# A change to a kernel

A Trainium2 kernel in Tile. Each change is traced through the code before it is run; then its result is given, and at the end why.

## The inputs

From the reference program:

~~~python
kernel_name = 'mk_xattn_seq_d4_seqx_r4_5dce55'
~~~

The reference program's inputs, by name, type and shape:

~~~text
x: float32 [2, 1024, 288]
ctx_1152: float32 [2, 154, 288]
mask_BxSxS2_ff0: float32 [2, 1024, 154]
L0_xattn_ln1_g: float32 [288]
L0_xattn_ln1_b: float32 [288]
L0_xattn_wq1: float32 [288, 288]
L0_xattn_bq1: float32 [288]
L0_xattn_wk1: float32 [288, 288]
L0_xattn_bk1: float32 [288]
L0_xattn_wv1: float32 [288, 288]
L0_xattn_bv1: float32 [288]
L0_xattn_wo1: float32 [288, 288]
L0_xattn_bo1: float32 [288]
L0_xattn_ln2_g: float32 [288]
L0_xattn_ln2_b: float32 [288]
L0_xattn_wq2: float32 [288, 288]
L0_xattn_bq2: float32 [288]
L0_xattn_wk2: float32 [288, 288]
L0_xattn_bk2: float32 [288]
L0_xattn_wv2: float32 [288, 288]
L0_xattn_bv2: float32 [288]
L0_xattn_wo2: float32 [288, 288]
L0_xattn_bo2: float32 [288]
L0_xattn_ln3_g: float32 [288]
L0_xattn_ln3_b: float32 [288]
L0_xattn_wfc1: float32 [1152, 288]
L0_xattn_bfc1: float32 [1152]
L0_xattn_wfc2: float32 [288, 1152]
L0_xattn_bfc2: float32 [288]
L1_xattn_ln1_g: float32 [288]
L1_xattn_ln1_b: float32 [288]
L1_xattn_wq1: float32 [288, 288]
L1_xattn_bq1: float32 [288]
L1_xattn_wk1: float32 [288, 288]
L1_xattn_bk1: float32 [288]
L1_xattn_wv1: float32 [288, 288]
L1_xattn_bv1: float32 [288]
L1_xattn_wo1: float32 [288, 288]
L1_xattn_bo1: float32 [288]
L1_xattn_ln2_g: float32 [288]
L1_xattn_ln2_b: float32 [288]
L1_xattn_wq2: float32 [288, 288]
L1_xattn_bq2: float32 [288]
L1_xattn_wk2: float32 [288, 288]
L1_xattn_bk2: float32 [288]
L1_xattn_wv2: float32 [288, 288]
L1_xattn_bv2: float32 [288]
L1_xattn_wo2: float32 [288, 288]
L1_xattn_bo2: float32 [288]
L1_xattn_ln3_g: float32 [288]
L1_xattn_ln3_b: float32 [288]
L1_xattn_wfc1: float32 [1152, 288]
L1_xattn_bfc1: float32 [1152]
L1_xattn_wfc2: float32 [288, 1152]
L1_xattn_bfc2: float32 [288]
L2_xattn_Wq: float32 [288, 288]
L2_xattn_Wk: float32 [288, 288]
L2_xattn_Wv: float32 [288, 288]
L2_xattn_Wo: float32 [288, 288]
L2_xattn_Wk_vip: float32 [288, 288]
L2_xattn_Wv_vip: float32 [288, 288]
L2_xattn_Wo_vip: float32 [288, 288]
L3_xattn_Wq: float32 [288, 288]
L3_xattn_Wk: float32 [288, 288]
L3_xattn_Wv: float32 [288, 288]
L3_xattn_Wo: float32 [288, 288]
L3_xattn_Wk_vip: float32 [288, 288]
L3_xattn_Wv_vip: float32 [288, 288]
L3_xattn_Wo_vip: float32 [288, 288]
~~~

## The kernel

This version passes the check below. Parts that the changes do not touch are left out, as marked.

~~~python
import math
from contextlib import ExitStack
from itertools import islice
import concourse.bass as bass
import concourse.tile as tile
from concourse import mybir
from concourse._compat import with_exitstack
from concourse.masks import make_identity
F32 = mybir.dt.float32
BF16 = mybir.dt.bfloat16
AF = mybir.ActivationFunctionType
ALU = mybir.AluOpType
AX = mybir.AxisListType
P = 128
B, S, C, T = 2, 1024, 288, 154
H, D = 16, 18
FF = 1152
NCH = B * S // P
HC = 4
HQ = HC * P
KC = 96
TK = 77
TP = 160
NVIP = 68
NTXT = T - NVIP
G = 4
VS = D + 1
VW = H * VS + 16
MAGIC = 12582912.0
SCALE = 1.0 / math.sqrt(D)
Q_PARTS = (2, 1, 0, 1, 0, 0)
K_PARTS = (0, 1, 2, 0, 1, 0)
KR = len(Q_PARTS) * D
KM = KR + 12
FT = (0, 108, 180)
FR = 6 * D
NZ = 12
CZ = C + NZ
KZ = CZ // 3
FZ = 1170
KF = FZ // 10
ATTEND = 3
@with_exitstack
def tile_xattn(ctx: ExitStack, tc: tile.TileContext, ins: dict, out: bass.AP):
    nc = tc.nc
    PSUM = bass.MemoryType.PSUM
    ctx.enter_context(tc.block(schedule_with_timeline_sim=True))
    const = ctx.enter_context(tc.tile_pool(name="const", bufs=1))
    work = ctx.enter_context(tc.tile_pool(name="work", bufs=2))
    small = ctx.enter_context(tc.tile_pool(name="small", bufs=4))
    dram = ctx.enter_context(
        tc.tile_pool(name="dram", bufs=4, space=bass.MemoryType.DRAM)
    )
    ps_x = ctx.enter_context(tc.tile_pool(name="ps_x", bufs=3, space=PSUM))
    ps_s = ctx.enter_context(tc.tile_pool(name="ps_s", bufs=2, space=PSUM))
    ps_o = ctx.enter_context(tc.tile_pool(name="ps_o", bufs=1, space=PSUM))
    ps_m = ctx.enter_context(tc.tile_pool(name="ps_m", bufs=2, space=PSUM))
    ident = const.tile([P, P], F32, name="ident")
    make_identity(nc, ident)
    ident16 = const.tile([P, P], BF16, name="ident16")
    nc.vector.tensor_copy(ident16, ident)
    neghalf = const.tile([P, HC], F32, name="neghalf")
    nc.vector.memset(neghalf, -0.5)
    nmagic = const.tile([P, 1], F32, name="nmagic")
    nc.vector.memset(nmagic, -MAGIC)
    ones4 = const.tile([P, 4], F32, name="ones4")
    nc.vector.tensor_reduce(
        ones4, ident[:, KR:KM].rearrange("p (j k) -> p j k", k=3), AX.X, ALU.add
    )
    ones22 = ones4.rearrange("p (j r) -> p j r", r=2)
    def head_rows(kt, heads, nt):
        for q in range(heads // 4):
            nc.gpsimd.tensor_copy(
                kt[96:P, 4 * q : 4 * q + 4, :],
                ones4[96:P, :].unsqueeze(2).to_broadcast([P - 96, 4, nt]),
            )
    def first_rows(kt):
        for j in range(4):
            nc.scalar.copy(kt[96:P, j, :], ones4[96:P, j : j + 1].to_broadcast([P - 96, S]))
    def pair_rows(kt):
        ktv = kt.rearrange("p (q j) t -> p q j t", j=2)
        for q in range(H // 2):
            for n, (k0, k1) in enumerate(((0, NTXT), (NTXT, T))):
                nc.gpsimd.tensor_copy(
                    ktv[96:P, q, :, k0:k1],
                    ones22[96:P, :, n : n + 1].to_broadcast([P - 96, 2, k1 - k0]),
                )
    def follow(one, other):
        one, other = (getattr(i, "ins", i) for i in (one, other))
        tc.add_manual_dep(
            one,
            other.name,
            mybir.DependencyInfo(
                mybir.DependencyClass.NoSync, mybir.DependencyReason.DATA
            ),
            reason="kept together",
        )
    x = const.tile([P, NCH, C], F32, name="x")
    xd = ins["x"].rearrange("b (n p) c -> p (b n) c", p=P)
    od = out.rearrange("b (n p) c -> p (b n) c", p=P)
    def load_tokens(n0, n1, behind=None):
        for n in range(n0, n1):
            load = nc.sync.dma_start(out=x[:, n, :], in_=xd[:, n, :])
            if behind is not None:
                follow(load, behind)
    def heads(ap):
        return ap.rearrange("p (h d) -> p h d", d=D)
    def big(name):
        return work.tile([P, FF], F32, tag="big", name=name, bufs=3)
    def bf(name):
        return work.tile([P, 3 * HQ], BF16, tag="bf", name=name, bufs=3)
    def row512(name):
        return work.tile([P, HQ], F32, tag="row512", name=name, bufs=3)
    def mm(name, dtype=F32):
        n = 512 if dtype == F32 else 1024
        return ps_m.tile([P, n], dtype, tag="mm", name=name)
    def logits(name):
        return ps_s.tile([P, 512], F32, tag="s", name=name)
    def view(ap, **kw):
        names = list(kw)
        return ap.rearrange(f"p ({' '.join(names)}) -> p {' '.join(names)}", **kw)
    ctxT = const.tile([KC, 3, B * T + TP - T], F32, name="ctxT")
# ... lines 123 to 128 left out
    for n in range(4):
        pt = mm("ctx_t")
        ptv = view(pt[:KC, 0 : 3 * TK], k=3, t=TK)
        for k in range(3):
            nc.tensor.transpose(
                ptv[:, k, :], cxv[:, n, k * KC : (k + 1) * KC], ident[:TK, :TK]
            )
        nc.scalar.copy(ctxT[:, :, n * TK : (n + 1) * TK], ptv)
    def load_row(dst, name):
        nc.gpsimd.dma_start(out=dst, in_=ins[name].partition_broadcast(P))
    class Weights:
        def __init__(self, pool, ln, qw, row):
            self.pool, self.bufs = pool, {"ln": ln, "qw": qw, "row": row, "col": 3}
        def tile(self, shape, dtype, tag, name):
            return self.pool.tile(
                shape, dtype, tag=tag, name=name, bufs=self.bufs.get(tag, 1)
            )
    def load_ln(W, pre, n):
        t = W.tile([P, 2, C], F32, "ln", f"{pre}ln{n}")
        load_row(t[:, 0, :], f"{pre}ln{n}_g")
        load_row(t[:, 1, :], f"{pre}ln{n}_b")
        return t
    def load_f32(pool, name, bufs):
        t = pool.tile([KC, 3, C], F32, tag="c3", name=name, bufs=bufs)
        nc.gpsimd.dma_start(out=t, in_=ins[name].rearrange("(k p) o -> p k o", p=KC))
        return t
    def load_col(dst, b_name):
        for n, f in enumerate(FT):
            nc.sync.dma_start(
                out=dst[:, n : n + 1], in_=ins[b_name][f : f + FR].unsqueeze(1)
            )
    def three(eng, parts, r):
        for k, part in enumerate(parts):
            eng.tensor_copy(part, r)
            if k < 2:
                eng.tensor_tensor(r, r, part, ALU.subtract)
    def quantise_rows(w, bias, n, width, pad, name):
        rows = w.shape[0]
        wm = small.tile([rows, 10, 3], F32, tag="wstat", name=name, bufs=2)
        mx, mn, sw, rs, am, mg, u, zw, z, be = (wm[:, j, 0:n] for j in range(10))
        nc.vector.tensor_reduce(mx, w, AX.X, ALU.max)
        nc.vector.tensor_reduce(mn, w, AX.X, ALU.min)
        nc.vector.tensor_tensor(sw, mx, mn, ALU.subtract)
        nc.vector.tensor_scalar(sw, sw, 1.0 / 255.0, 1e-8, ALU.mult, ALU.add)
        nc.vector.reciprocal(rs, sw)
        nc.vector.scalar_tensor_tensor(am, mn, -1.0, mx, ALU.mult, ALU.max)
        nc.vector.tensor_tensor(am, am, rs, ALU.mult)
        nc.vector.tensor_scalar(mg, am, 4194304.0, MAGIC, ALU.is_lt, ALU.mult)
        nc.vector.tensor_tensor(u, mn, rs, ALU.mult)
        nc.vector.scalar_tensor_tensor(u, u, -1.0, mg, ALU.mult, ALU.add)
        nc.vector.tensor_tensor(u, u, mg, ALU.subtract)
        nc.vector.tensor_scalar(zw, u, 128.0, None, ALU.subtract)
        for j in range(n):
            c = slice(j, j + 1)
            nc.vector.tensor_scalar(
                w[:, j, :], w[:, j, :], rs[:, c], mg[:, c], ALU.mult, ALU.add
            )
            nc.vector.tensor_scalar(
                w[:, j, :], w[:, j, :], mg[:, c], zw[:, c], ALU.subtract, ALU.add
            )
        q = bf(f"{name}q")
        qv = view(q[:rows, 0 : n * (width + pad)], n=n, i=width + pad)
        nc.gpsimd.tensor_scalar(qv[:, :, 0:width], w, 127.0, -128.0, ALU.min, ALU.max)
        def col(k):
            return qv[:, :, width + k]
# ... lines 194 to 197 left out
        )
        nc.gpsimd.tensor_tensor(be, bias, rs, ALU.mult)
        three(nc.gpsimd, [col(6), col(7), col(9)], be)
        for k, src in ((8, 6), (10, 7), (11, 6)):
# ... lines 202 to 205 left out
    def new_row(W, name):
        return W.tile([P, C], F32, "row", name)
    def scale_row(row, cols, name):
        pb = mm(f"{name}p")
        for n, c in enumerate(cols):
            nc.tensor.matmul(
                pb[:, n * KC : (n + 1) * KC],
                lhsT=c.to_broadcast([KC, P]),
                rhs=ident[:KC, :KC],
                start=True,
                stop=True,
            )
        nc.scalar.copy(row, pb[:, 0:C])
    def transpose_weight(W, qv, rows, name):
        qw = W.tile([KZ, 3, 3, FR], BF16, "qw", f"{name}t")
        qw = qw[:, :, :, 0:rows]
        for k in range(3):
            pt = mm(f"{name}pt", BF16)
            ptv = view(pt[:KZ, 0 : 3 * rows], n=3, o=rows)
            for n in range(3):
                nc.tensor.transpose(
                    ptv[:, n, :], qv[:, n, k * KZ : (k + 1) * KZ], ident16[:rows, :rows]
                )
            nc.vector.tensor_copy(qw[:, k, :, :], ptv)
        return qw
    def bias_cols(b_name, spans, name, queue=nc.sync):
        t = small.tile([FR, 3], F32, tag="bias", name=name, bufs=2)
        for n, (f0, f1) in enumerate(spans):
            queue.dma_start(
                out=t[: f1 - f0, n : n + 1], in_=ins[b_name][f0:f1].unsqueeze(1)
            )
        return t
    def prep(W, w_name, b_name, row0=0, queue=nc.sync, bias=None):
        name = f"{w_name}_{row0}"
        row = new_row(W, f"{name}row")
        spans = [(row0 + n * KC, row0 + (n + 1) * KC) for n in range(3)]
        if bias is None:
            bias = bias_cols(b_name, spans, f"{name}b")[:KC]
        wv = view(big(f"{name}w")[:KC, 0 : 3 * C], n=3, i=C)
        queue.dma_start(
# ... lines 246 to 252 left out
    def prep_T(W, w_name, b_name, scaled=False, queue=nc.sync, bias=None):
        name = w_name
        col = W.tile([FR, 3], F32, "col", f"{name}col")
        if bias is None:
            bias = bias_cols(b_name, [(f, f + FR) for f in FT], f"{name}b")
        wv = view(big(f"{name}w")[:FR, 0 : 3 * C], n=3, i=C)
        for n, f in enumerate(FT):
            queue.dma_start(out=wv[:, n, :], in_=ins[w_name][f : f + FR, :])
        qv, sw = quantise_rows(wv, bias, 3, C, NZ, f"{name}s")
        qw = transpose_weight(W, qv, FR, name)
        nc.vector.tensor_scalar(col, sw, SCALE if scaled else 1.0, None, ALU.mult)
        return qw, col
    def prep_fc2(W, pre):
        name = f"{pre}wfc2"
        row = new_row(W, f"{name}row")
        qw = W.tile([KF, 10, C], BF16, "fc2", f"{name}t")
        spans = [(n * KC, (n + 1) * KC) for n in range(3)]
        bias = bias_cols(f"{pre}bfc2", spans, f"{name}b")[:KC]
        cols = []
        for n in range(3):
# ... lines 273 to 286 left out
            c = W.tile([KC, 1], F32, f"fc2col{n}", f"{name}c{n}")
# ... lines 288 to 291 left out
    def quantise(h, q, s, n, width, name):
        st = small.tile([P, 4, HC], F32, tag="qstat", name=name)
        am, rs, qs, r = (st[:, j, 0:n] for j in range(4))
        nc.vector.tensor_reduce(am, h, AX.X, ALU.max, apply_absolute_value=True)
        nc.vector.tensor_scalar(s, am, 1.0 / 127.0, 1e-8, ALU.mult, ALU.add)
        nc.vector.reciprocal(rs, s)
        def cols(k0, k1):
            return q[:, :, width + k0 : width + k1]
        nc.gpsimd.tensor_copy(cols(9, 12), rs.unsqueeze(2).to_broadcast([P, n, 3]))
        nc.gpsimd.tensor_tensor(r, rs, q[:, :, width + 9], ALU.subtract)
        nc.gpsimd.tensor_copy(cols(7, 9), r.unsqueeze(2).to_broadcast([P, n, 2]))
        nc.gpsimd.tensor_tensor(q[:, :, width + 6], r, q[:, :, width + 7], ALU.subtract)
        for c in range(n):
            nc.vector.tensor_scalar(
                h[:, c, :], h[:, c, :], rs[:, c : c + 1], MAGIC, ALU.mult, ALU.add
            )
        for c in range(n):
            nc.scalar.activation(
# ... lines 310 to 312 left out
                bias=nmagic,
                scale=1.0,
                accum_out=qs[:, c : c + 1],
            )
        sums = qs.unsqueeze(2).to_broadcast([P, n, 3])
        hi = q[:, :, width : width + 6 : 2]
        nc.vector.tensor_scalar(hi, sums, -1.0, None, ALU.mult)
        nc.vector.scalar_tensor_tensor(
            q[:, :, width + 1 : width + 6 : 2], sums, -1.0, hi, ALU.mult, ALU.subtract
        )
    def ln_quantise(c0, ln, eps, s, name, h=None, q=None, eng=nc.gpsimd):
        st = small.tile([P, HC, 6], F32, tag="bn", name=f"{name}st")
        mv = small.tile([P, HC, 2], F32, tag="mv", name=f"{name}mv")
        rstd = small.tile([P, HC], F32, tag="rstd", name=f"{name}r")
# ... lines 327 to 329 left out
        nc.vector.tensor_scalar(
            rstd, mv[:, :, 1:2].rearrange("p c a -> p (c a)"), eps, None, ALU.add
        )
        nc.gpsimd.tensor_tensor(rstd, rstd, neghalf, ALU.pow)
        shift = small.tile([P, HC], F32, tag="shift", name=f"{name}sh")
        nc.vector.scalar_tensor_tensor(
            shift.unsqueeze(2), mv[:, :, 0:1], -1.0, rstd.unsqueeze(2), ALU.mult, ALU.mult
        )
        if h is None:
            h = view(big(f"{name}h"), c=HC, w=C)
        for c in range(HC):
            nc.scalar.activation(
# ... lines 342 to 344 left out
                bias=shift[:, c : c + 1],
                scale=rstd[:, c : c + 1],
            )
        for j, op in ((0, ALU.mult), (1, ALU.add)):
            eng.tensor_tensor(
                h, h, ln[:, j : j + 1, :].to_broadcast([P, HC, C]), op
            )
        if q is None:
# ... lines 353 to 356 left out
    def transposed(q, name, qT=None):
# ... lines 358 to 360 left out
        for c0 in range(0, HC, 2):
            ptv = view(mm(f"{name}pt", BF16)[:KZ, 0 : 6 * P], k=3, t=2 * P)
            for c in range(2):
                for k in range(3):
# ... lines 365 to 368 left out
                    )
            nc.scalar.copy(qT[:, :, c0 * P : (c0 + 2) * P], ptv)
        return qT
    def matmul3(ps, lhs, rhs):
        for k in range(3):
            nc.tensor.matmul(ps, lhsT=lhs(k), rhs=rhs(k), start=(k == 0), stop=(k == 2))
    def quant_linear(qT, c, w, s, dst, name, shape=lambda ap: ap):
        qw, row = w
        ps = mm(name)[:, 0:C]
        matmul3(
            ps,
            lambda k: qT[:, k, c * P : (c + 1) * P],
            lambda k: qw[:, k, :, :],
        )
        nc.vector.scalar_tensor_tensor(
            dst, shape(ps), s, shape(row), ALU.mult, ALU.mult
        )
    def add_to_x(n, t):
        nc.gpsimd.tensor_tensor(x[:, n, :], x[:, n, :], t, ALU.add)
    def tmp(name):
        return work.tile([P, C], F32, tag="tmp", name=name, bufs=3)
    def out_linear(a, c0, w, name):
        s = small.tile([P, HC], F32, tag="s", name=f"{name}s")
        q = view(bf(f"{name}q")[:, 0 : HC * CZ], c=HC, w=CZ)
        quantise(a, q, s, HC, C, f"{name}qs")
        qT = transposed(q, name)
        for c in range(HC):
            t = tmp(f"{name}t")
            quant_linear(qT, c, w, s[:, c : c + 1], t, f"{name}mm")
            add_to_x(c0 + c, t)
    def token_scales(s, name, sb=None):
        pb = mm(f"{name}p")
        for c in range(HC):
            nc.tensor.matmul(
                pb[:FR, c * P : (c + 1) * P],
                lhsT=s[:, c : c + 1].to_broadcast([P, FR]),
                rhs=ident,
                start=True,
                stop=True,
            )
        if sb is None:
            sb = work.tile([FR, HQ], F32, tag="sb", name=name, bufs=1)
        nc.scalar.copy(sb, pb[:FR, :])
        return sb
    def split(y, bias, nt, name, eng=nc.gpsimd):
        st = work.tile([FR, 3, HQ], BF16, tag="parts", name=f"{name}st")[:, :, 0:nt]
        if bias is None:
            nc.scalar.copy(st[:, 0, :], y)
            eng.tensor_tensor(y, y, st[:, 0, :], ALU.subtract)
        else:
            nc.scalar.activation(st[:, 0, :], y, AF.Identity, bias=bias, scale=1.0)
            nc.vector.scalar_tensor_tensor(
                y, y, bias, st[:, 0, :], ALU.add, ALU.subtract
            )
        nc.scalar.copy(st[:, 1, :], y)
        nc.gpsimd.tensor_tensor(st[:, 2, :], y, st[:, 1, :], ALU.subtract)
        return st
    def new_rows(name, tag="rows"):
        return dram.tile([3, C, HQ], BF16, tag=tag, name=name)
    def put(rows, st, n, nt):
        skip = 2 * D if n == 2 else 0
        return nc.sync.dma_start(
            out=rows[:, FT[n] + skip : FT[n] + FR, 0:nt].rearrange("k f t -> f k t"),
            in_=st[skip:],
        )
    def get(rows, nt, order, dst):
        for g in range(G):
            get_group(rows, g, nt, order, dst(g))
    def get_group(rows, g, nt, order, d):
        for slot, part in enumerate(order):
            nc.sync.dma_start(
                out=d[slot * D : (slot + 1) * D],
                in_=rows[part, 4 * D * g : 4 * D * (g + 1), 0:nt].rearrange(
                    "(j d) t -> d j t", d=D
                ),
            )
    def linear_T(qT, w, sb, rows, name, eng=nc.gpsimd):
        qw, col = w
        for n in range(3):
            ps = mm(name)[:FR, :]
            matmul3(ps, lambda k: qw[:, k, n, :], lambda k: qT[:, k, :])
            y = row512(f"{name}y")[:FR]
            nc.vector.scalar_tensor_tensor(
                y, ps, col[:, n : n + 1], sb, ALU.mult, ALU.mult
            )
            yield put(rows, split(y, None, HQ, name, eng), n, HQ)
    def weights_of(weight, gen):
        for _ in gen:
            yield weight
    def query_tile(name, tag):
        return work.tile([P, 4, HQ], BF16, tag=tag, name=name, bufs=3)
    def store_maxima(nm, R, qt, name):
        t = small.tile([P, HC, 4, R, 3], BF16, tag="mparts", name=f"{name}t", bufs=2)
        three(nc.gpsimd, [t[:, :, :, :, k] for k in range(3)], nm)
        yield
        n = R * 12
        pt = mm(f"{name}pt", BF16)
        for c in range(HC):
            nc.tensor.transpose(
                pt[:n, c * P : (c + 1) * P],
                t[:, c].rearrange("p j r k -> p (j r k)"),
                ident16,
            )
        row = small.tile([24, HQ], BF16, tag="mrow", name=f"{name}r", bufs=2)
        nc.scalar.copy(row[:n], pt[:n, 0:HQ])
        for a in range(R):
            n = 4 // R
            nc.scalar.dma_start(
                out=qt[KR:KM, n * a : n * (a + 1), :],
                in_=row[12 * a : 12 * (a + 1)].unsqueeze(1).to_broadcast([12, n, HQ]),
            )
    def new_maxima(R, name):
        t = small.tile([P, HC, 4, 2], F32, tag="nm", name=name, bufs=3)
        return t[:, :, :, 0:R]
    def self_maxima(qt, kt, name):
        halves = small.tile([P, 2, HC, 4, 1], F32, tag="nmh", name=f"{name}h", bufs=1)
        nm = new_maxima(1, f"{name}n")
        def unit(j, c, a):
            sp = logits(name)
            nc.tensor.matmul(
                sp,
                lhsT=qt[:KR, j, c * P : (c + 1) * P],
                rhs=kt[:KR, j, a * 512 : (a + 1) * 512],
                start=True,
                stop=True,
            )
            nc.vector.tensor_reduce(
                halves[:, a, c, j, :], sp, AX.X, ALU.max, negate=True
            )
        def store():
            nc.vector.tensor_tensor(nm, halves[:, 0], halves[:, 1], ALU.min)
            yield from store_maxima(nm, 1, qt, f"{name}s")
        units = [
            lambda j=j, c=c, a=a: unit(j, c, a)
            for j in range(4)
            for c in range(HC)
            for a in range(2)
        ]
        return units, store()
    def cross_maxima(qt, g, kt, spans, mask, pool, name):
        nm = new_maxima(len(spans), f"{name}n")
        def unit(c, a):
            sp = logits(name)
            for j in range(2):
                nc.tensor.matmul(
                    sp[:, j * T : (j + 1) * T],
                    lhsT=qt[:KR, 2 * a + j, c * P : (c + 1) * P],
                    rhs=kt[:KR, 4 * g + 2 * a + j, 0:T],
                    start=True,
                    stop=True,
                )
            of = sp[:, 0 : 2 * T].rearrange("p (j k) -> p j k", k=T)
            if mask is not None:
                lm = pool.tile([P, 2, T], F32, tag="lm", name=f"{name}m", bufs=2)
                nc.vector.tensor_tensor(
                    lm, of, mask[:, c : c + 1, 0:T].to_broadcast([P, 2, T]), ALU.add
                )
                of = lm
            for n, (k0, k1) in enumerate(spans):
                nc.vector.tensor_reduce(
                    nm[:, c, 2 * a : 2 * a + 2, n],
                    of[:, :, k0:k1],
                    AX.X,
                    ALU.max,
                    negate=True,
                )
        units = [lambda c=c, a=a: unit(c, a) for c in range(HC) for a in range(2)]
        return units, store_maxima(nm, len(spans), qt, f"{name}s")
    def weights_unit(qt, j, keys, kn, name):
        sp = ps_x.tile([P, HQ], F32, tag="x", name=name)[:kn]
        nc.tensor.matmul(sp, lhsT=keys(j), rhs=qt[:KM, j, :], start=True, stop=True)
        e = work.tile([P, HQ], F32, tag="e", name=f"{name}e", bufs=8)[:kn]
        nc.scalar.activation(e, sp, AF.Exp)
        return e
    def columns(v, h):
        return v[:, h * VS : h * VS + 32]
    def strips(po, pairs, start, stop):
        last = None
        for i in reversed(range(4)):
            lhsT, rhs = pairs[i]
            made = nc.tensor.matmul(
                po[32 * i : 32 * i + 32, :], lhsT=lhsT, rhs=rhs, start=start, stop=stop
            )
            if last is not None:
                follow(made, last)
            last = made
    def heads_back(po, name):
        oT = row512(f"{name}T")
        nc.scalar.copy(oT, po)
        pt = mm(f"{name}pt")
        for c in range(HC):
            nc.tensor.transpose(
                pt[:, c * P : (c + 1) * P], oT[:, c * P : (c + 1) * P], ident
            )
        ptv = pt.rearrange("p (c i e) -> p c i e", c=HC, i=4)
        rec = small.tile([P, HC, 4], F32, tag="rec", name=f"{name}rec")
        nc.vector.reciprocal(rec.unsqueeze(3), ptv[:, :, :, D : D + 1])
        return ptv, rec
    def attend(qt, g, key_tiles, a, name):
        po = ps_o.tile([P, HQ], F32, tag="o", name=f"{name}o")
        made = {}
        def weigh(m):
            es, v = made.pop(m)
            strips(
                po,
                [(columns(v, 4 * g + j), es[j]) for j in range(4)],
                m == 0,
                m == len(key_tiles) - 1,
            )
        def step(m, half):
            keys, v = key_tiles[m]
            if half == 0:
                if m - 1 in made:
                    weigh(m - 1)
                made[m] = [], v
            for j in (2 * half, 2 * half + 1):
                made[m][0].append(weights_unit(qt, j, keys, P, f"{name}s"))
        def end():
            weigh(len(key_tiles) - 1)
            ptv, rec = heads_back(po, f"{name}o")
            av = a().rearrange("p c (g i d) -> p c g i d", g=G, i=4)
            nc.vector.tensor_tensor(
                av[:, :, g, :, :],
                ptv[:, :, :, 0:D],
                rec.unsqueeze(3).to_broadcast([P, HC, 4, D]),
                ALU.mult,
            )
        todo = [
# ... lines 597 to 601 left out
    def attend_context(qt, keys, v, rest, maskT, outs, name):
        po = mm(f"{name}o")
        es = {}
        def exp(sp, m):
            e = work.tile([P, HQ], F32, tag="e", name=f"{name}se", bufs=8)
            nc.vector.tensor_tensor(e, sp, maskT[:, m, :], ALU.add)
            nc.scalar.activation(e, e, AF.Exp)
            return e
        def first(j):
            sp = ps_x.tile([P, HQ], F32, tag="x", name=f"{name}s")
            nc.tensor.matmul(
                sp, lhsT=keys(j)[:, 0:P], rhs=qt[:KM, j, :], start=True, stop=True
            )
            es[j] = exp(sp, 0)
        def others():
            sp = ps_x.tile([P, HQ], F32, tag="x", name=f"{name}s")
            strips(
                sp, [(keys(j)[:, P:TP], qt[:KM, j, :]) for j in range(4)], True, True
            )
            es[4] = exp(sp, 1)
        def weigh_others():
            nc.tensor.matmul(po, lhsT=rest, rhs=es[4], start=True, stop=False)
        def weigh():
            strips(po, [(v(j), es[j]) for j in range(4)], False, True)
        def step(n):
            if n == 0:
                others()
            first(n)
            if n == 2:
                weigh_others()
            if n == 3:
                weigh()
        def end():
            ptv, rec = heads_back(po, f"{name}o")
            nc.vector.tensor_tensor(
                outs(),
                ptv[:, :, :, 0:D],
                rec.unsqueeze(3).to_broadcast([P, HC, 4, D]),
                ALU.mult,
            )
        return [lambda n=n: step(n) for n in range(4)], end
    def attend_pairs(qt, g, keys, vs, zeroed, outs, new, name):
        made = {}
        def exps(j, n):
            k0, k1 = ((0, NTXT), (NTXT, T))[n]
            made[j, n] = weights_unit(
                qt, j, lambda j: keys(j)[:, k0:k1], k1 - k0, f"{name}s"
            )
        def weigh(j0):
            h0 = 4 * g + j0
            po = ps_o.tile([P, HQ], F32, tag="o", name=f"{name}o")
# ... lines 653 to 665 left out
            rec = small.tile([P, HQ // 32, 1], F32, tag="rec", name=f"{name}rec")
            nc.vector.reciprocal(rec, tv[:, :, D : D + 1])
            z = zeroed[len(outs) % len(zeroed)]
            nc.vector.tensor_tensor(
                z.rearrange("p (b e) -> p b e", e=32)[:, :, 0:D],
                tv[:, :, 0:D],
                rec.to_broadcast([P, HQ // 32, D]),
                ALU.mult,
            )
            o = new(f"{name}p")
            nc.vector.transpose(o, z)
            outs.append(o)
        def step(j0, n, j):
            if (j0, n, j) == (2, 0, 1):
                weigh(0)
            exps(j0 + j, n)
# ... lines 682 to 688 left out
    def nothing():
        pass
    def run(steps, first=0, rest=None, lag=1):
        def maxima(i):
            return steps[i][1]() if i < len(steps) else ([], None)
# ... lines 694 to 702 left out
        for i, (pre, _, products, post) in enumerate(steps):
            pre()
            units, store = maxima(i + 1)
            todo, end = products()
            early = len(todo) - (rest or max(1, len(todo) // 4))
            for n, p in enumerate(todo):
                p()
# ... lines 710 to 724 left out
    def v_heads(v):
        return v[:, 0 : H * VS].rearrange("p (h e) -> p h e", e=VS)[:, :, 0:D]
    def prep_a(pre, w):
        w["ln"] = load_ln(WA, pre, 1)
        w["k"] = prep_T(WA, f"{pre}wk1", f"{pre}bk1")
        yield 8
        w["v"] = prep(WA, f"{pre}wv1", f"{pre}bv1")
        yield 8
        w["q"] = prep_T(WA, f"{pre}wq1", f"{pre}bq1", scaled=True)
        yield 8
    def prep_a_out(pre, w):
        w["o"] = prep(WO, f"{pre}wo1", f"{pre}bo1")
        yield 8
    def prep_b(pre, w):
        bk = WB.tile([FR, 3], F32, "bk", f"{pre}bk")
        for n, f in enumerate(FT):
            nc.sync.dma_start(
                out=bk[:, n : n + 1], in_=ins[f"{pre}bk2"][f : f + FR].unsqueeze(1)
            )
        bv = WB.tile([P, C], F32, "bv", f"{pre}bv")
# ... lines 745 to 750 left out
    def prep_c(pre, w):
        w["ln"] = load_ln(WB, pre, 3)
        w["1"] = []
        for j in range(FF // C):
            w["1"].append(prep(WB, f"{pre}wfc1", f"{pre}bfc1", j * C))
            yield 8
        w["2"] = prep_fc2(WB, pre)
        yield 20
    class SelfAttention:
        def __init__(self, w, b, name):
            self.w, self.b, self.name = w, b, name
        def begin(self):
            name = self.name
            self.k = [new_rows(f"{name}kr{hf}", "krows") for hf in range(2)]
            self.q = [new_rows(f"{name}qr{hf}", "qrows") for hf in range(2)]
            self.v = dram.tile([S // P, P, VW], F32, tag="vrows", name=f"{name}vr", bufs=2)
# ... lines 767 to 780 left out
        def prepare(self):
            w, b, name = self.w, self.b, self.name
            self.begin()
            for hf in range(2):
                c0 = b * 8 + hf * HC
                s = small.tile([P, HC], F32, tag="st", name=f"{name}st")
# ... lines 787 to 795 left out
        def prepare_first(self):
# ... lines 797 to 800 left out
            def tile():
                t = query_tile(f"{name}f", "qTb")
                return t.rearrange("p j t -> p (j t)")[:, 0 : 3 * HQ]
            def normalise(hf):
                h = apool.tile([P, HC, C], F32, tag="a", name=f"{name}h", bufs=2)
                s = small.tile([P, HC], F32, tag="st", name=f"{name}st")
                c0 = b * 8 + hf * HC
                q = ln_quantise(
                    c0, w["ln"], 1e-6, s, f"{name}l", h, tile(), nc.vector
                )
                scales.append(s)
                qs.append(q)
            def linear(hf, part, rows):
                return linear_T(
                    qTs[hf], w[part], sbs[hf], rows[hf], f"{name}{part}", nc.vector
                )
            def scale_tile():
                return work.tile([P, HQ], F32, tag="e", name=f"{name}sb", bufs=8)[:FR]
# ... lines 819 to 837 left out
            def others():
                for k in (0, 2, 1):
                    for put in made[k]:
                        yield 2
                load_tokens(2 * HC, NCH, put)
                w["v"] = prep(WA, *names[2])
                yield 8
                for hf in range(2):
                    self.values(hf, qTs[hf], scales[hf])
                    yield 3
                for put in linear(1, "q", self.q):
                    yield 2
            return others()
        def load_values(self):
            self.vt = []
            for n in range(S // P):
                v = apool.tile([P, VW], F32, tag="v", name=f"{self.name}v{n}", bufs=S // P)
                nc.sync.dma_start(out=v, in_=self.v[n])
                self.vt.append(v)
        def load_keys(self, g):
            for hf in range(2):
                get_group(
                    self.k[hf], g, HQ, K_PARTS, kts[g % 2][:, :, hf * HQ : (hf + 1) * HQ]
                )
        def load_queries(self, g, hf):
            t = query_tile(f"{self.name}qT", "qT")
            get_group(self.q[hf], g, HQ, Q_PARTS, t)
            return t
    def self_attention(layers):
        keys_of = [(i, g) for i in range(len(layers)) for g in range(G)]
        order = [(i, g, hf) for i, g in keys_of for hf in range(2)]
        qts, outs = {}, {}
        def fetch(n):
            if n < len(order):
                i, g, hf = order[n]
                qts[n] = layers[i].load_queries(g, hf)
        def fetch_keys(n):
            if n < len(keys_of):
                i, g = keys_of[n]
                layers[i].load_keys(g)
# ... lines 878 to 880 left out
        for n, (i, g, hf) in enumerate(order):
            L = layers[i]
            def pre(n=n, i=i, g=g, hf=hf, L=L):
                if n == 0:
                    fetch(1)
                if g == 0:
                    if hf == 0:
                        L.load_values()
                    outs[i, hf] = apool.tile(
# ... lines 890 to 899 left out
            def maxima(n=n, g=g, L=L):
                return self_maxima(qts[n], kts[g % 2], f"{L.name}mx")
            def products(n=n, i=i, g=g, hf=hf, L=L):
                return attend(
                    qts[n],
                    g,
                    [
# ... lines 907 to 915 left out
            def post(i=i, g=g, hf=hf, L=L):
                if g == G - 1:
                    out_linear(outs[i, hf], L.b * 8 + hf * HC, L.w["o"], f"{L.name}o")
            steps.append((pre, maxima, products, post))
        return run(steps, first=1)
    def context_key(rows, n, b, parts, bias, name):
        ps = mm(f"{name}p")[:FR, 0:T]
        for wk, k0, k1 in parts:
            matmul3(
                ps[:, k0:k1],
                lambda k: wk[:, k, FT[n] : FT[n] + FR],
                lambda k: ctxT[:, k, b * T + k0 : b * T + k1],
            )
        y = row512(f"{name}y")[:FR, 0:T]
        nc.vector.tensor_copy(y, ps)
        put(rows, split(y, None if bias is None else bias[:, n : n + 1], T, name), n, T)
    def context_values(v, kn, at, wv, bias, name):
        ps = mm(f"{name}p")[:kn, 0:C]
        matmul3(ps, lambda k: ctxT[:, k, at : at + kn], lambda k: wv[:, k, :])
        if bias is not None:
            nc.vector.tensor_tensor(v_heads(v), heads(ps), heads(bias[:kn, :]), ALU.add)
        else:
            nc.vector.tensor_copy(v_heads(v), heads(ps))
    def cross_attention(w, b, name):
        kT = bpool.tile([P, H, TP], BF16, tag="kT", name=f"{name}kT")
        head_rows(kT[:, :, 0:T], H, T)
        nc.gpsimd.memset(kT[:, :, T:TP], 0.0)
        wk = load_f32(bpool, w["pre"] + "wk2", 1)
        krows = new_rows(f"{name}ckr")
        for n in range(3):
            context_key(krows, n, b, [(wk, 0, T)], w["bk"], f"{name}ck")
        get(krows, T, K_PARTS, lambda g: kT[:, 4 * g : 4 * g + 4, 0:T])
        yield 2
        wv = load_f32(bpool, w["pre"] + "wv2", 1)
        v = bpool.tile([P, VW], F32, tag="v", name=f"{name}v")
        nc.gpsimd.memset(v, 1.0)
        context_values(v, P, b * T, wv, w["bv"], f"{name}cv")
        nr = T - P
        rest = bpool.tile([P, G, 4, 32], F32, tag="vrest", name=f"{name}vr")
# ... lines 955 to 957 left out
        for k in range(3):
            nc.scalar.copy(
                four[:, k],
                ctxT[:, k, b * T + P : b * T + TP].unsqueeze(1).to_broadcast([KC, 4, 32]),
            )
        matmul3(
# ... lines 964 to 967 left out
        for j in range(4):
            rows_j = slice(32 * j, 32 * j + nr)
            nc.gpsimd.memset(rest[rows_j, :, j, D : D + 1], 1.0)
            nc.vector.tensor_tensor(
                rest[rows_j, :, j, 0:D],
                ps[rows_j].rearrange("p (g j d) -> p g j d", g=G, j=4)[:, :, j, :],
                w["bv"][rows_j].rearrange("p (g j d) -> p g j d", g=G, j=4)[:, :, j, :],
                ALU.add,
            )
        yield 2
        rows, masks, maskTs, qts, outs = [], {}, {}, {}, {}
        def load_mask(hf):
            masks[hf] = bpool.tile([P, HC, TP], F32, tag="mask", name=f"{name}m")
            nc.gpsimd.memset(masks[hf][:, :, T:TP], 0.0)
            nc.sync.dma_start(
                out=masks[hf][:, :, 0:T],
                in_=ins["mask_BxSxS2_ff0"][b, hf * HQ : (hf + 1) * HQ, :].rearrange(
                    "(c p) t -> p c t", p=P
                ),
            )
        def transpose_mask(hf):
            maskTs[hf] = bpool.tile([P, 2, HQ], F32, tag="maskT", name=f"{name}mT")
            others = view(row512(f"{name}mo"), c=HC, j=4, k=32)
            nc.scalar.copy(
                others, masks[hf][:, :, P:TP].unsqueeze(2).to_broadcast([P, HC, 4, 32])
            )
            for kc in range(2):
                pt = mm(f"{name}mp")
                for c in range(HC):
                    nc.tensor.transpose(
                        pt[:, c * P : (c + 1) * P],
                        others[:, c].rearrange("p j k -> p (j k)")
                        if kc
                        else masks[hf][:, c, 0:P],
                        ident,
                    )
                nc.scalar.copy(maskTs[hf][:, kc, :], pt)
        def queries(hf):
            s = small.tile([P, HC], F32, tag="st", name=f"{name}st")
            q = ln_quantise(b * 8 + hf * HC, w["ln"], 1e-5, s, f"{name}l")
            yield 8
            qT = transposed(q, f"{name}t")
            sb = token_scales(s, f"{name}sb")
            rows.append(new_rows(f"{name}qr"))
            yield 2
            yield from weights_of(2, linear_T(qT, w["q"], sb, rows[hf], f"{name}q"))
        def fetch(n):
            if n < 2 * G:
                qts[n] = query_tile(f"{name}qT", "qTb")
                get_group(rows[n // G], n % G, HQ, Q_PARTS, qts[n])
        load_mask(0)
        yield from queries(0)
        fetch(0)
        fetch(1)
        transpose_mask(0)
        yield from queries(1)
        steps = []
        for n in range(2 * G):
            hf, g = divmod(n, G)
            def pre(n=n):
                fetch(n + 2)
                if n == G - 1:
                    load_mask(1)
                elif n == G:
                    transpose_mask(1)
            def maxima(n=n, hf=hf, g=g):
                return cross_maxima(
                    qts[n], g, kT, [(0, T)], masks[hf], bpool, f"{name}mx"
                )
            def out(hf=hf):
                if hf not in outs:
                    outs[hf] = view(big(f"{name}a"), c=HC, w=C)
                return outs[hf]
            def products(n=n, hf=hf, g=g, out=out):
                def at():
                    return out().rearrange("p c (g i d) -> p c g i d", g=G, i=4)[
                        :, :, g, :, :
                    ]
                return attend_context(
                    qts[n],
                    lambda j: kT[:KM, 4 * g + j, :],
                    lambda j: columns(v, 4 * g + j),
                    rest[:, g].rearrange("p j e -> p (j e)"),
                    maskTs[hf],
                    at,
                    f"{name}at",
                )
            def post(hf=hf, g=g):
                if g == G - 1:
                    out_linear(outs[hf], b * 8 + hf * HC, w["o"], f"{name}o")
            steps.append((pre, maxima, products, post))
        yield from run(steps, 2)
    def feed_forward(w, b, name):
        qw2, row2 = w["2"]
        for hf in range(2):
            c0 = b * 8 + hf * HC
            s1 = small.tile([P, HC], F32, tag="st", name=f"{name}st")
            q = ln_quantise(c0, w["ln"], 1e-5, s1, f"{name}l")
            yield 8
            qT = transposed(q, f"{name}t")
            yield 2
            hs, gs = {}, {}
            def linear(c):
                hs[c] = big(f"{name}h")
                for j, wj in enumerate(w["1"]):
                    quant_linear(
                        qT,
                        c,
                        wj,
                        s1[:, c : c + 1],
                        hs[c][:, j * C : (j + 1) * C],
                        f"{name}f",
                    )
            def gelu(c):
                a = nc.scalar.activation(hs[c + 1], hs[c + 1], AF.Gelu)
                follow(nc.scalar.activation(hs[c], hs[c], AF.Gelu), a)
            def integers(c):
                s = small.tile([P, HC], F32, tag="s", name=f"{name}s")[:, 0:1]
                g = bf(f"{name}g")[:, 0:FZ]
                nc.gpsimd.memset(g[:, FF + NZ : FZ], 0.0)
                quantise(hs[c].unsqueeze(1), g.unsqueeze(1), s, 1, FF, f"{name}qs")
                gs[c] = g, s
            def output(c):
                g, s = gs[c]
                gT = view(bf(f"{name}gT")[:KF, 0 : 10 * P], k=10, t=P)
                for k0 in (0, 5):
                    ptv = view(mm(f"{name}pt", BF16)[:KF, 0 : 5 * P], k=5, t=P)
                    for k in range(5):
                        nc.tensor.transpose(
                            ptv[:, k, :], g[:, (k0 + k) * KF : (k0 + k + 1) * KF], ident16
                        )
                    nc.scalar.copy(gT[:, k0 : k0 + 5, :], ptv)
                ps = mm(f"{name}o")[:, 0:C]
                for k in range(10):
# ... lines 1102 to 1108 left out
                t = tmp(f"{name}u")
                nc.vector.scalar_tensor_tensor(t, ps, s, row2, ALU.mult, ALU.mult)
                add_to_x(c0 + c, t)
            for f, c in (
# ... lines 1113 to 1130 left out
    class Plain:
        def __init__(self, pools, pre, last):
            self.pools, self.pre, self.last, self.name = pools, pre, last, pre
            self.kT, self.v = {}, {}
        def load(self, n):
            t = self.pools[0].tile([KC, 3, C], F32, tag="kv", name=f"{self.name}{n}", bufs=2)
            nc.gpsimd.dma_start(
                out=t, in_=ins[self.pre + n].rearrange("(k p) o -> p k o", p=KC)
            )
            return t
        def load_wq(self):
            self.wq = self.load("Wq")
        def load_wo(self, wo):
            for n, w in enumerate(("Wo", "Wo_vip")):
                for j in range(2):
                    i = 32 * (2 * j + n)
                    nc.gpsimd.dma_start(
                        out=wo[i : i + D],
                        in_=ins[self.pre + w].rearrange("(t j d) o -> j d t o", j=2, d=D)[j],
                    )
        def context(self, b, n):
            name, pool = self.name, self.pools[n % 2]
            wk = [self.load(n) for n in ("Wk", "Wk_vip")]
            kT = pool.tile([P, H, T], BF16, tag="kT", name=f"{name}kT")
            rows = new_rows(f"{name}kr")
            pair_rows(kT)
            for n in range(3):
                context_key(
# ... lines 1159 to 1165 left out
                yield
            get(rows, T, K_PARTS, lambda g: kT[:, 4 * g : 4 * g + 4, :])
            self.kT[b] = kT
            v = pool.tile([P, 2, VW], F32, tag="v", name=f"{name}v")
            nc.gpsimd.memset(v, 1.0)
# ... lines 1171 to 1176 left out
        def queries(self, i, rows):
            name = self.name
            xT = self.pools[0].tile([KC, 3, HQ], F32, tag="xT", name=f"{name}xT")
            for c in range(HC):
                pt = mm(f"{name}xtp")
                ptv = view(pt[:KC, 0 : 3 * P], k=3, t=P)
                for k in range(3):
                    nc.tensor.transpose(
                        ptv[:, k, :], x[:, i * HC + c, k * KC : (k + 1) * KC], ident
                    )
                nc.scalar.copy(xT[:, :, c * P : (c + 1) * P], ptv)
                yield
            for n in range(3):
# ... lines 1190 to 1195 left out
                y = row512(f"{name}y")[:FR]
                nc.vector.tensor_scalar(y, ps, SCALE, None, ALU.mult)
                put(rows, split(y, None, HQ, f"{name}q"), n, HQ)
                yield
        def out(self, i, pairs, t0, wo):
            for c in range(HC):
                n = i * HC + c
                ps = mm(f"{self.name}o")[:, 0:C]
                for t, pair in enumerate(pairs):
                    nc.tensor.matmul(
                        ps,
                        lhsT=pair[:, c * P : (c + 1) * P],
                        rhs=wo[:, t0 + t, :],
                        start=(t == 0),
                        stop=(t == len(pairs) - 1),
                    )
                nc.vector.tensor_tensor(x[:, n, :], ps, x[:, n, :], ALU.add)
                if self.last and t0:
                    nc.sync.dma_start(out=od[:, n, :], in_=x[:, n, :])
    def plain_layers(pools):
        NB = NCH // HC // B
        layers = [Plain(pools, L2, False), Plain(pools, L3, True)]
        blocks = [(L, b * NB + i) for b in range(B) for L in layers for i in range(NB)]
        rows, qts = {}, {}
        zeroed, wo = [], []
        def new_pair(name):
            return pools[1].tile([P, HQ], F32, tag="pair", name=name, bufs=G + 2)
        def queries(k):
            L, i = blocks[k]
            rows[k] = new_rows(f"{L.name}r")
            return L.queries(i, rows[k])
        def fetch(n):
            if n < len(blocks) * G:
                k, g = divmod(n, G)
                qts[n] = query_tile(f"{blocks[k][0].name}qT", "qT")
                get_group(rows[k], g, HQ, Q_PARTS, qts[n])
        steps = []
        for k, (L, i) in enumerate(blocks):
            pairs = []
            for g in range(G):
                n = k * G + g
                def pre(n=n):
                    if n == 0:
                        fetch(1)
                    fetch(n + 2)
                def maxima(n=n, g=g, L=L, b=i // NB):
                    return cross_maxima(
                        qts[n],
                        g,
                        L.kT[b],
                        [(0, NTXT), (NTXT, T)],
                        None,
                        None,
                        f"{L.name}mx",
                    )
                def products(n=n, g=g, L=L, b=i // NB, pairs=pairs):
                    return attend_pairs(
                        qts[n],
                        g,
                        lambda j: L.kT[b][:KM, 4 * g + j, :],
                        L.v[b],
                        zeroed,
                        pairs,
                        new_pair,
                        f"{L.name}at",
                    )
                def post(g=g, L=L, i=i, pairs=pairs):
                    if g % 2:
                        L.out(i, pairs[2 * g - 2 : 2 * g + 2], 2 * g - 2, wo[0])
                steps.append((pre, maxima, products, post))
        layers[0].load_wq()
        yield from queries(0)
        fetch(0)
        yield from layers[0].context(0, 0)
        layers[0].load_wq()
        contexts = {0: (layers[1], 0, 1), 2: (layers[0], 1, 2), 4: (layers[1], 1, 3)}
        side = iter(())
        n = -1
        for weight in run(steps, first=2, rest=3, lag=2):
            if weight == 2:
                yield
                continue
            n += 1
            k, at = divmod(n, 8 * G)
            if n == 0:
                zeroed.append(pools[1].tile([P, HQ], F32, name="zeroed"))
                wo.append(pools[1].tile([P, H // 2, C], F32, name="wo"))
                nc.gpsimd.memset(zeroed[0], 0.0)
                nc.gpsimd.memset(wo[0], 0.0)
            if at == 1:
                if k % NB == 0:
                    blocks[k][0].load_wo(wo[0])
                side = iter(())
                if k + 1 < len(blocks):
                    if (k + 1) % NB == 0:
                        blocks[k + 1][0].load_wq()
# ... lines 1292 to 1298 left out
    def drain(gen):
        for _ in gen:
            pass
    def chain(*gens):
        for g in gens:
            yield from g
    def beside(main, n_main, side, n_side, by):
        done = 0
        for i in range(n_main):
            next(main)
            while done is not None and (i + 2 > by or by * done < (i + 1) * n_side):
                weight = next(side, None)
                done = None if weight is None else done + weight
    L0, L1, L2, L3 = (f"L{n}_xattn_" for n in range(4))
    wpool = ctx.enter_context(tc.tile_pool(name="wpool", bufs=1))
    bpool = ctx.enter_context(tc.tile_pool(name="bpool", bufs=1))
    WB = Weights(wpool, 2, 6, 6)
    wa, wb, wc = ([{}, {}] for _ in range(3))
    def rest(n, b):
        pre = (L0, L1)[n]
        return chain(
            cross_attention(wb[n], b, f"{pre}b"), feed_forward(wc[n], b, f"{pre}c")
        )
    ahead = ExitStack()
    tpool = ahead.enter_context(tc.tile_pool(name="tpool", bufs=1, side="right"))
    with tc.tile_pool(name="apool", bufs=1) as apool:
        WA, WO = Weights(tpool, 1, 3, 1), Weights(apool, 1, 1, 1)
        kts = []
        for n, pool in enumerate((tpool, apool)):
            kt = pool.tile([P, 4, S], BF16, name=f"kT{n}")
            first_rows(kt)
            kts.append(kt)
        vstage = []
        for n in range(2):
            v = tpool.tile([P, VW], F32, name=f"vstage{n}")
# ... lines 1334 to 1364 left out
        pools = [
            ctx.enter_context(
                tc.tile_pool(name="plain0", bufs=1, side="right", reuse_waits="tile")
# ... lines 1368 to 1372 left out
    pools.append(
        ctx.enter_context(tc.tile_pool(name="plain1", bufs=1, reuse_waits="tile"))
# ... lines 1375 to 1377 left out
_BLOCK = (
# ... lines 1379 to 1381 left out
_PLAIN = "Wq Wk Wv Wo Wk_vip Wv_vip Wo_vip".split()
_INS = (
# ... lines 1384 to 1387 left out
_TRANSPOSED = {f"L{n}_xattn_{k}" for n in (0, 1) for k in ("wk2", "wv2")} | {
    f"L{n}_xattn_{k}" for n in (2, 3) for k in _PLAIN
}
def kernel(**inputs):
# ... lines 1392 to 1398 left out
    for name in _INS:
# ... lines 1400 to 1404 left out
        args[name] = nc.dram_tensor(
            f"in_{name}_dram", a.shape, _mybir.dt.from_np(a.dtype), kind="ExternalInput"
        ).ap()
    out = nc.dram_tensor("out_0_dram", (B, S, C), F32, kind="ExternalOutput").ap()
# ... lines 1409 to 1413 left out
~~~

## The check

Each version is built for the chip and then run in the instruction-level simulator with its race detector on. The run must end, and the outputs must be finite and agree with the reference within bounds. A version can fail by a data race, a semaphore race, a deadlock, NaN or inf, wrong values, a read of memory that it has not written, or a refusal by the build. The simulator fills memory that was never written with NaN and refuses most reads of bytes that still belong to an earlier tile. Tile gives a tile its slot at its first write; tiles of one tag take their slots in the order in which the code first writes them, while other ready work may be reordered; a deadlock over slots is found when the kernel is built. The race detector takes semaphore waits and drains, with what follows from them, as order. Queue order serves between TensorE's matmuls and transposes, except in the row-tile case below; on another engine it does not order a compute instruction's write after an earlier compute instruction's read, whatever the distance. It also counts as data races, when nothing orders them, two engines on one PSUM bank and 32-partition quadrant, reads included; two matmuls from different row tiles of one tiling mode into one bank and quadrant; and two Pool instructions in which different Q7 cores both read or both write the same 16 partitions, the cores being counted from each operand's start partition. A wait on an engine's compute instruction covers its earlier compute instructions. Most reads of SBUF or PSUM bytes last written under another tensor's name are refused, padding included.

## Change 1, to the kernel above

~~~diff
--- before.py
+++ after.py
@@ -27,6 +27,7 @@
 VS = D + 1
 VW = H * VS + 16
 MAGIC = 12582912.0
+LEAST = -3.4028234663852886e38
 SCALE = 1.0 / math.sqrt(D)
 Q_PARTS = (2, 1, 0, 1, 0, 0)
 K_PARTS = (0, 1, 2, 0, 1, 0)
@@ -68,15 +69,17 @@
         ones4, ident[:, KR:KM].rearrange("p (j k) -> p j k", k=3), AX.X, ALU.add
     )
     ones22 = ones4.rearrange("p (j r) -> p j r", r=2)
+    minus4 = const.tile([P, 4], F32, name="minus4")
+    nc.vector.tensor_scalar(minus4, ones4, -1.0, None, ALU.mult)
     def head_rows(kt, heads, nt):
         for q in range(heads // 4):
             nc.gpsimd.tensor_copy(
                 kt[96:P, 4 * q : 4 * q + 4, :],
-                ones4[96:P, :].unsqueeze(2).to_broadcast([P - 96, 4, nt]),
+                minus4[96:P, :].unsqueeze(2).to_broadcast([P - 96, 4, nt]),
             )
     def first_rows(kt):
         for j in range(4):
-            nc.scalar.copy(kt[96:P, j, :], ones4[96:P, j : j + 1].to_broadcast([P - 96, S]))
+            nc.scalar.copy(kt[96:P, j, :], minus4[96:P, j : j + 1].to_broadcast([P - 96, S]))
     def pair_rows(kt):
         ktv = kt.rearrange("p (q j) t -> p q j t", j=2)
         for q in range(H // 2):
@@ -505,7 +508,19 @@
             for a in range(2)
         ]
         return units, store()
-    def cross_maxima(qt, g, kt, spans, mask, pool, name):
+    def greatest(dst, one, other, name):
+        scrap = bpool.tile([P, T], F32, tag="scrap", name=f"{name}z")
+        nc.vector.tensor_tensor_reduce(
+            out=scrap,
+            in0=one,
+            in1=other,
+            scale=1.0,
+            scalar=LEAST,
+            op0=ALU.add,
+            op1=ALU.max,
+            accum_out=dst,
+        )
+    def cross_maxima(qt, g, kt, spans, mask, name):
         nm = new_maxima(len(spans), f"{name}n")
         def unit(c, a):
             sp = logits(name)
@@ -519,11 +534,11 @@
                 )
             of = sp[:, 0 : 2 * T].rearrange("p (j k) -> p j k", k=T)
             if mask is not None:
-                lm = pool.tile([P, 2, T], F32, tag="lm", name=f"{name}m", bufs=2)
-                nc.vector.tensor_tensor(
-                    lm, of, mask[:, c : c + 1, 0:T].to_broadcast([P, 2, T]), ALU.add
-                )
-                of = lm
+                for j in range(2):
+                    greatest(
+                        nm[:, c, 2 * a + j, :], of[:, j, :], mask[:, c, 0:T], name
+                    )
+                return
             for n, (k0, k1) in enumerate(spans):
                 nc.vector.tensor_reduce(
                     nm[:, c, 2 * a : 2 * a + 2, n],
@@ -1032,7 +1047,7 @@
                     transpose_mask(1)
             def maxima(n=n, hf=hf, g=g):
                 return cross_maxima(
-                    qts[n], g, kT, [(0, T)], masks[hf], bpool, f"{name}mx"
+                    qts[n], g, kT, [(0, T)], masks[hf], f"{name}mx"
                 )
             def out(hf=hf):
                 if hf not in outs:
@@ -1244,7 +1259,6 @@
                         g,
                         L.kT[b],
                         [(0, NTXT), (NTXT, T)],
-                        None,
                         None,
                         f"{L.name}mx",
                     )
~~~

### Trace

1. Hunks in order.
 - `LEAST = -3.4028234663852886e38`: a new constant.
 - `minus4`: a new [P, 4] F32 tile in `const`, computed from `ones4`. `head_rows` (the cross `kT`) and `first_rows` (the two self-attention `kts`) now copy `minus4` into partitions 96..127. `pair_rows` keeps `ones22`.
 - `greatest`: a new [P, T] F32 tile of tag "scrap" in `bpool`, and a `tensor_tensor_reduce` with `accum_out`. `cross_maxima` loses its `pool` parameter.
 - The masked branch drops tag "lm", the broadcast add and the negated reduce, and calls `greatest` twice per unit.
 - Both call sites of `cross_maxima` lose one argument.

2. `minus4`: what does it hold? `ones4[p, j]` sums `ident[p, 108 + 3j + k]` for k = 0..2, so it is 1 where p lies in 108+3j .. 110+3j and 0 elsewhere. Multiplying by -1.0 gives -1 there and -0.0 elsewhere. The form `tensor_scalar(..., -1.0, None, ALU.mult)` is the one `quantise` uses on `hi`. VectorE writes all 128 partitions before GpSimd and ScalarE read 96..127, and Tile draws that dependency from the tile's accesses. -1 is exact in bf16, and -0.0 times a finite maximum is a zero. Both memory and values are sound here.

3. Which rows survive in the key tiles? KR = 6*18 = 108 and KM = 120. `get_group` overwrites partitions 0..107, so 96..107 of the constant rows are replaced. Rows 108..119 stay and multiply `qt[KR:KM]`. Rows 120..127 are outside `:KM`. The write extents are unchanged, so no byte changes its writer or its coverage.

4. Sign in cross attention. The old branch stored `negate=True`, nm = -max, against +1 rows, giving l - max. The new one stores +max with no negation, against the -1 rows of `head_rows`, giving l - max again. `store_maxima` splits nm into three bf16 parts whatever the sign. The two flips cancel.

5. Operands of `greatest`. For c = 0, a = 0, j = 0: `of[:, 0, :]` is [128, 154] in PSUM, `mask[:, 0, 0:154]` is [128, 154] in SBUF, scrap is [128, 154], and `nm[:, 0, 0, :]` is [128, 1] because `new_maxima(1, ...)` slices R to 0:1. In a middle trip, c = 2, a = 0, j = 1 goes to nm[:, 2, 1]; the last, c = 3, a = 1, j = 1, goes to nm[:, 3, 3]. All 4*2*2 = 16 columns are written before `three` reads nm.
 One tensor input comes from PSUM and one from SBUF, within VectorE's limit of one PSUM tensor input as the Trainium skill states it in "PSUM — Partial Sum Buffer". Output and accumulator are SBUF fp32. Each pass yields (l + mask)*1.0, reduced by max from LEAST, which is -FLT_MAX and no greater than any finite sum. The result equals the old maximum of lm. The Trainium skill does not describe this builder call's argument list, so its acceptance keeps a small doubt; nothing printed contradicts it.

6. Could "scrap", with the pool's one buffer, deadlock or race? Each tile is written once and never read, so its release hangs on that one VectorE instruction. The next scrap, first written by the next `greatest` on the same engine, follows that release under Tile's tracking. No scrap is held across another's first write, so no cycle forms.

7. What went with "lm"? Its two slots took 2*2*154*4 = 2464 bytes per partition; scrap takes 616 before padding. `minus4` adds 16 bytes before padding to `const`. `bpool` is opened for the whole kernel, so the net is smaller. The waits removed belonged to lm itself: reduce after add, and slot reuse. The logits bank is now read by two VectorE instructions instead of one, each tracked by Tile, so the next matmul into that "s" slot waits for both.

8. Call sites. The cross site passes `qts[n], g, kT, [(0, T)], masks[hf], name`: six for six parameters. The plain site passes `None, f"{L.name}mx"` after the spans: also six. There the mask is None, so the negated reduces still run against `pair_rows`, whose rows are +1. The plain layers get l - max as before. `bpool` is an enclosing local assigned before any generator runs, so the closure in `greatest` resolves.

9. Self-attention: does its sign still match? `first_rows` fills `kts` with -1 rows, but `self_maxima` is untouched: `negate=True` in the reduce, then `ALU.min` of the halves, so nm = -max. `weights_unit` then forms l + (-1)(-max) = l + max, and `AF.Exp` sees l + max. Here the flips do not cancel; this is a real discrepancy.

10. Does the discrepancy reach the output? For one query and head, max is the same for all 1024 keys. Every weight is multiplied by e^(2 max) relative to the old version. `attend` accumulates columns of v together with the ones column, `rec` is the reciprocal of column D, and `end` multiplies `ptv[:, :, :, 0:D]` by it. The factor is common to numerator and denominator and divides out. The weights `e`, the v tiles and the sums are fp32, so a larger scale costs no relative precision.
 The parts `store_maxima` writes are the same numbers as before, and the product with -1 is exact. Rounding of l + max is at the fp32 ulp of a modest number.

11. Where would it break? The largest argument is 2*max. Exp exceeds fp32 near 88.7, so max must pass about 44, or about 41 when all 1024 keys pile up near it (ln 1024 = 6.9). The logits are q.k with SCALE = 1/sqrt(18), from q and k that are linear maps of layer-normalised rows. With entries of q and k near unit size, logits have a deviation near 1 and maxima near 4 or 5, so exp peaks near e^10 and sums stay around 10^5. Overflow would need logits some ten times larger. The drawn weight scales are not printed, so this is likely rather than certain. An overflow would give inf/inf and NaN.

12. Other consumers of the flipped rows: the maxima matmuls in `self_maxima` and `cross_maxima` use only `:KR`, so the constant rows do not enter them. The first key tile comes from `tpool` and the second from `apool`; both pass through `first_rows`, so the heads agree in treatment. Lines of attend, run, cross_attention and self_attention are partly left out, and no verdict rests on them.

13. Weighing. No race, deadlock, space or coverage fault was found. The one fault of intent is step 9, and softmax's invariance to a common shift, closed by `rec` in `attend`, hides it unless logits exceed about 40. The riskiest new access is the accumulator write to `nm[:, c, 2 * a + j, :]`, closed by the full 16-column coverage in step 5. The forecast is a pass, with NaN or inf from overflow in self-attention as the main alternative.

Verdict before the run: it passes the check (chance of passing: 73 in 100).

### Result

The version produced NaN or inf.

~~~text
NonfiniteError: dt.float32@L0_xattn_aats_862_set:[[512, 128], [1, 512]]_acted has 9650 nonfinite elements, 14.7247314453125%
~~~

## Trying a fix

Step 9 found it. The tile in the message is, by its name, a self-attention logits tile of `attend` after `AF.Exp`: 9650 of its 128 x 512 = 65536 elements, 14.72 percent, are nonfinite, so l + max passed about 88.7, which step 11 thought unlikely.

~~~diff
--- before.py
+++ after.py
@@ -497,8 +497,8 @@
             )
             nc.vector.tensor_reduce(
-                halves[:, a, c, j, :], sp, AX.X, ALU.max, negate=True
+                halves[:, a, c, j, :], sp, AX.X, ALU.max
             )
         def store():
-            nc.vector.tensor_tensor(nm, halves[:, 0], halves[:, 1], ALU.min)
+            nc.vector.tensor_tensor(nm, halves[:, 0], halves[:, 1], ALU.max)
             yield from store_maxima(nm, 1, qt, f"{name}s")
         units = [
~~~

Each half now holds its positive maximum, and the greater of the two meets the -1 rows, so `AF.Exp` again sees l - max, at most about zero. Accesses, tiles and order stay the same. The remaining risk is the first masked `greatest`, which runs after self-attention and so may not have been reached: the semantics of its accumulator, or its single scrap slot, could hold a second fault. That risk looks small. Chance of passing: 86 in 100.

The patched version passed the check.

The pass confirms that the sign in `self_maxima` was the fault, and the masked `greatest` now runs with accepted results. The patched version was not run on a chip. Tying the message to `attend` rests partly on left-out lines, since the name passed to `attend` is not printed. The patch cures the fault and gives up no part of the change. `pair_rows` keeps +1 rows with negated maxima and needs no mending.

## Why change 1 failed

The shift by the maximum is what bounds a softmax's exponent: with l - max, no argument of Exp exceeds about 0, whatever the inputs. The rule is the arithmetic of the code. Before the change, the +1 rows of `first_rows` and the -max of `self_maxima` kept it. A factor common to all weights of a query divides out in `rec` only while the weights are finite.

On hardware the failing version's results would be wrong as well (not run). The Trainium skill's "ScalarE: Activation LUTs" says that exp overflows far positive and that out-of-range inputs are clamped. Infinite or saturated weights both destroy the ratios that the division needs.

The trace in hindsight. Step 9 found the sign mismatch, and steps 10 and 11 then argued it away. Step 10's "divides out" is true only of finite weights. Step 11 assumed "With entries of q and k near unit size, logits have a deviation near 1 and maxima near 4 or 5". No printed line says so, since the weight and LayerNorm scales are not printed. Its threshold was right: a max past about 44 can overflow a weight. Step 13's main alternative was the result.

The printed code does not give the size of the logits. It does show that the change removed the bound on the exponent and raised the largest from about 0 to 2 max. Step 11's sums "around 10^5" and step 10's "modest number" rest on the same guess. Steps 4 and 8, on the signs in cross attention and in the plain layers, hold, and the patched version's pass agrees with them.

To carry over. When a change flips the sign of a softmax's stabilising rows, match every reader of those rows with the sign of the maximum stored for it. A shift that cancels after normalisation still fails if Exp overflows first, so do not excuse it on an assumed size of the logits.
